# Re-sizing of the expert-phase SBUF rings and prefetch depths, with the output scatter issued earlier on POOL

A Trainium2 kernel in raw Bass for eight cores, reviewed for correctness before it was run.

## The reference

~~~python
import numpy as np
import jax
import jax.numpy as jnp
def _softmax(x, axis=-1):
    return jax.nn.softmax(x, axis=axis)
def _gelu(x):
    return jax.nn.gelu(x, approximate=True)
def _silu(x):
    return jax.nn.silu(x)
def _sigmoid(x):
    return jax.nn.sigmoid(x)
def _layernorm(x, axis=-1, eps=1e-5):
    m = jnp.mean(x, axis=axis, keepdims=True)
    v = jnp.var(x, axis=axis, keepdims=True)
    return (x - m) / jnp.sqrt(v + eps)
def _scatter_add(tgt, idx, src, axis=0):
    return tgt.at[idx].add(src)
def _segment_sum(src, seg, n):
    return jax.ops.segment_sum(src, seg, n)
kernel_name = 'mk_seq_postln_d1_jaxref_1024_1dc81e'
def setup_inputs(seed: int = 0):
    np.random.seed(seed)
    _w = jnp.asarray
    def _L0_attn_setup():
        import jax, jax.numpy as jnp
        import numpy as np
        N_HEADS = 16
        CHUNK = 128
        def _phi(x):
            return jax.nn.elu(x) + 1.0
        key = jax.random.key(seed)
        ks = jax.random.split(key, 5)
        d = 1024
        scale = (2.0 / (d + d)) ** 0.5
        W = lambda k: jax.random.normal(k, (d, d), jnp.float32) * scale
        return {'x': jax.random.normal(ks[0], (4, 4096, d), jnp.float32), 'Wq': W(ks[1]), 'bq': jnp.zeros((d,), jnp.float32), 'Wk': W(ks[2]), 'bk': jnp.zeros((d,), jnp.float32), 'Wv': W(ks[3]), 'bv': jnp.zeros((d,), jnp.float32), 'Wo': W(ks[4]), 'bo': jnp.zeros((d,), jnp.float32)}
    _L0_attn_in = _L0_attn_setup()
    def _L0_ffn_setup():
        import jax, jax.numpy as jnp
        import numpy as np
        TOP_K = 2
        key = jax.random.key(seed)
        k1, k2, k3 = jax.random.split(key, 3)
        B, S, H, E = (4, 2048, 1024, 8)
        x = jax.random.normal(k1, (B, S, H), dtype=jnp.float32)
        gate_w = jax.random.normal(k2, (E, H), dtype=jnp.float32) / np.sqrt(H)
        gate_b = jnp.zeros((E,), dtype=jnp.float32)
        expert_w = jax.random.normal(k3, (E, H, H), dtype=jnp.float32) / np.sqrt(H)
        expert_b = jnp.zeros((E, H), dtype=jnp.float32)
        return {'x': x, 'gate_w': gate_w, 'gate_b': gate_b, 'expert_w': expert_w, 'expert_b': expert_b}
    _L0_ffn_in = _L0_ffn_setup()
    _d = {
        "L0_attn_x": _L0_attn_in["x"],
        "L0_attn_Wq": _L0_attn_in["Wq"],
        "L0_attn_bq": _L0_attn_in["bq"],
        "L0_attn_Wk": _L0_attn_in["Wk"],
        "L0_attn_bk": _L0_attn_in["bk"],
        "L0_attn_Wv": _L0_attn_in["Wv"],
        "L0_attn_bv": _L0_attn_in["bv"],
        "L0_attn_Wo": _L0_attn_in["Wo"],
        "L0_attn_bo": _L0_attn_in["bo"],
        "L0_ffn_gate_w": _L0_ffn_in["gate_w"],
        "L0_ffn_gate_b": _L0_ffn_in["gate_b"],
        "L0_ffn_expert_w": _L0_ffn_in["expert_w"],
        "L0_ffn_expert_b": _L0_ffn_in["expert_b"],
    }
    _x0 = _d["L0_attn_x"]
    _d["L0_attn_x"] = jax.random.normal(jax.random.fold_in(jax.random.key(seed), 1), (8, 4096, 1024), dtype=_x0.dtype)
    del _x0
    return _d
def reference(L0_attn_x, L0_attn_Wq, L0_attn_bq, L0_attn_Wk, L0_attn_bk, L0_attn_Wv, L0_attn_bv, L0_attn_Wo, L0_attn_bo, L0_ffn_gate_w, L0_ffn_gate_b, L0_ffn_expert_w, L0_ffn_expert_b):
    def _L0_attn_ref(x, Wq, bq, Wk, bk, Wv, bv, Wo, bo):
        import jax, jax.numpy as jnp
        import numpy as np
        N_HEADS = 16
        CHUNK = 128
        def _phi(x):
            return jax.nn.elu(x) + 1.0
        b, s, dm = x.shape
        h = N_HEADS
        d = dm // h
        def proj(W, bias):
            y = x @ W.T + bias
            return y.reshape(b, s, h, d).transpose(0, 2, 1, 3).reshape(b * h, s, d)
        q = _phi(proj(Wq, bq))
        k = _phi(proj(Wk, bk))
        v = proj(Wv, bv)
        C = CHUNK
        n = s // C
        to_chunks = lambda t: t.reshape(b * h, n, C, d).transpose(1, 0, 2, 3)
        qc, kc, vc = (to_chunks(q), to_chunks(k), to_chunks(v))
        mask = jnp.tril(jnp.ones((C, C), bool))
        def step(carry, inp):
            S, z = carry
            qi, ki, vi = inp
            scores = jnp.einsum('bqd,bkd->bqk', qi, ki)
            scores = jnp.where(mask, scores, jnp.zeros((), scores.dtype))
            num = jnp.einsum('bqk,bkd->bqd', scores, vi) + jnp.einsum('bqd,bde->bqe', qi, S)
            kcum = jnp.cumsum(ki, axis=1) + z[:, None, :]
            den = jnp.sum(qi * kcum, axis=-1, keepdims=True)
            out = num / den
            S2 = S + jnp.einsum('bkd,bke->bde', ki, vi)
            z2 = z + ki.sum(axis=1)
            return ((S2, z2), out)
        init = (jnp.zeros((b * h, d, d), x.dtype), jnp.zeros((b * h, d), x.dtype))
        _, outs = jax.lax.scan(step, init, (qc, kc, vc))
        out = outs.transpose(1, 0, 2, 3).reshape(b, h, s, d).transpose(0, 2, 1, 3).reshape(b, s, dm)
        return out @ Wo.T + bo
    def _L0_ffn_ref(x, gate_w, gate_b, expert_w, expert_b):
        import jax, jax.numpy as jnp
        import numpy as np
        TOP_K = 2
        gates = jax.nn.softmax(jnp.einsum('bsh,eh->bse', x, gate_w) + gate_b, axis=-1)
        top_gates, top_idx = jax.lax.top_k(gates, TOP_K)
        expert_out = jnp.einsum('bsh,eoh->bseo', x, expert_w) + expert_b
        selected = jnp.take_along_axis(expert_out, top_idx[..., None], axis=2)
        return (selected * top_gates[..., None]).sum(axis=2)
    x = L0_attn_x
    x = _layernorm(x + _L0_attn_ref(x, L0_attn_Wq, L0_attn_bq, L0_attn_Wk, L0_attn_bk, L0_attn_Wv, L0_attn_bv, L0_attn_Wo, L0_attn_bo), axis=-1)
    x = _layernorm(x + _L0_ffn_ref(x, L0_ffn_gate_w, L0_ffn_gate_b, L0_ffn_expert_w, L0_ffn_expert_b), axis=-1)
    return x
~~~

## The kernel before

This version passed the check below.

Parts that the change does not touch are left out, as marked.

~~~python
import numpy as np
from contextlib import ExitStack
import concourse.bass as bass
import concourse.mybir as mybir
from concourse.bass_utils import run_bass_kernel_spmd
F32 = mybir.dt.float32
BF16 = mybir.dt.bfloat16
I32 = mybir.dt.int32
U32 = mybir.dt.uint32
AF = mybir.ActivationFunctionType
ALU = mybir.AluOpType
AX = mybir.AxisListType
S = 4096
DM = 1024
NE = 8
KB = 8
NCH = 32
NSC = 8
CAP = 4096
NROW = NE * CAP + 128
NT = 39
NDYN = 31
FW = 1048
F_TOK, F_POS, F_GATE = 1040, 1041, 1043
BW = 1056
OOB = 1 << 20
EPS = 1e-5
W_AT = 16512
ORDER = [0, 1, 2, 4, 5, 6, 3, 7]
C_TRI, C_IOTA, C_B16, C_B32, C_P, C_T1 = 0, 128, 144, 160, 176, 177
C_BQ, C_BK, C_BV, C_GB, C_GW, C_TOK = 178, 186, 194, 202, 210, 274
C_N = 306
class Streams:
    def __init__(self, nc, es):
        self.nc = nc
        self.es = es
        self.q = {k: [] for k in ("PE", "DVE", "ACT", "POOL", "SP")}
        self.sem = {}
        self.seen = {k: {} for k in self.q}
    def _sem(self, name):
        if name not in self.sem:
            self.sem[name] = [self.es.enter_context(self.nc.semaphore(name)), 0]
        return self.sem[name]
    def wait(self, eng, *toks):
        for tok in toks:
            if tok is None or tok[1] <= 0:
                continue
            name, val = tok
            if self.seen[eng].get(name, 0) >= val:
                continue
            self.seen[eng][name] = val
            h = self._sem(name)[0]
            self.q[eng].append(lambda e, h=h, v=val: e.wait_ge(h, v))
    def op(self, eng, fn, inc=None, k=1):
        if inc is None:
            self.q[eng].append(fn)
            return None
        s = self._sem(inc)
        s[1] += k
        h = s[0]
        self.q[eng].append(lambda e, fn=fn, h=h, k=k: fn(e).then_inc(h, k))
        return (inc, s[1])
    def last(self, name):
        return (name, self._sem(name)[1])
def build():
    nc = bass.Bass("TRN2", target_bir_lowering=False)
    ext = lambda n, sh, d=F32: nc.dram_tensor(n, sh, d, kind="ExternalInput").ap()
    dx = ext("x", [S, DM])
    dxt = ext("xt", [NSC, 128, KB, 512])
    dw = [ext(n, [128, KB, DM]) for n in ("wq", "wk", "wv", "wo")]
    dew = ext("ew", [NE, 128, KB, DM])
    deb = ext("eb", [NE, DM])
    dbo = ext("bo", [128, DM])
    dcb = ext("cb", [128, C_N])
    dcc = ext("cc", [128, 256])
    dout = nc.dram_tensor("out", [S, DM], F32, kind="ExternalOutput").ap()
    drm = lambda n, sh, d: nc.dram_tensor(n, sh, d, kind="Internal").ap()
    escr = drm("escr", [NE, 128, KB * DM], BF16)
    xs = drm("xs", [NROW, BW], BF16)
    xfd = drm("xfd", [NROW, FW], F32)
    y2d = drm("y2d", [S, DM], F32)
    es = ExitStack()
    sb = lambda n, sh, d: es.enter_context(nc.sbuf_tensor(n, sh, d))
    W = [sb(f"W{k}", [128, 8 * DM], BF16) for k in range(KB)]
    wcol = lambda m, k, c0, n: W[k][:, m * DM + c0: m * DM + c0 + n]
    xt = [[wcol(4, k, j * 512, 512) for k in range(KB)] for j in range(2)]
    qt = [[wcol(5, f, j * 512, 512) for f in range(KB)] for j in range(2)]
    kt = [[wcol(6, f, j * 512, 512) for f in range(KB)] for j in range(2)]
    msc = [[wcol(7, 2 * j + hf, 0, 1024) for hf in range(2)] for j in range(2)]
    attn = [wcol(7, 4 + j, 0, 1024) for j in range(2)]
    attnT = [wcol(7, 6 + j, 0, 1024) for j in range(2)]
    AR = sb("AR", [128, 18144], F32)
    ar_at = [0]
    def area(n, d=F32):
        per = 1 if d == F32 else 2
        lo = ar_at[0] * per
        ar_at[0] += n // per
        return (AR[:] if d == F32 else AR[:].bitcast(d))[:, lo:lo + n]
    vext_t = area(8320, BF16)
    vext = lambda j, c: vext_t[:, j * 4160 + c * 1040: j * 4160 + (c + 1) * 1040]
    tmp = area(2048)
    x0c = [area(1024) for j in range(2)]
    ktm = [area(1024, BF16) for j in range(2)]
    x1b = [area(BW, BF16) for j in range(3)]
    x1T = [area(1024, BF16) for j in range(2)]
    cbc = area(1024)
    S_b = [area(1040, BF16) for j in range(2)]
    xf = [area(FW) for j in range(4)][::-1]
    padt = xf[3]
    ar_end = ar_at[0]
    ar_at[0] = 0
    NXT, NXF, NY = 7, 6, 6
    xTb = [area(1024, BF16) for j in range(NXT)]
    XF = [area(FW) for j in range(NXF)]
    Y = [area(1024) for j in range(NY)]
    xb = [area(1040, BF16) for j in range(2)]
    assert ar_end == 18144 and ar_at[0] <= ar_end - FW
    S_f = sb("S_f", [128, 520], F32)
    cb = sb("cbs", [128, C_N], F32)
    id_b = sb("id_b", [128, 128], BF16)
    stri_b = sb("stri_b", [128, 128], BF16)
    ones_b = sb("ones_b", [128, 128], BF16)
    gw_b = sb("gw_b", [128, 64], BF16)
    eb16 = sb("eb16", [16, 1024], BF16)
    tok_i = sb("tok_i", [128, 32], I32)
    acc16 = [sb(f"acc16{j}", [128, 16], BF16) for j in range(2)]
    lnst = [sb(f"lnst{j}", [128, 12], F32) for j in range(3)]
    mnv = [sb(f"mnv{j}", [128, 2], F32) for j in range(3)]
    rstd = [sb(f"rstd{j}", [128, 1], F32) for j in range(3)]
    nmr = [sb(f"nmr{j}", [128, 1], F32) for j in range(3)]
    epst = sb("epst", [128, 1], F32)
    nht = sb("nht", [128, 1], F32)
    rden = [sb(f"rden{j}", [128, 16], F32) for j in range(2)]
    lg = [sb(f"lg{j}", [128, 8], F32) for j in range(2)]
    ngm = [sb(f"ngm{j}", [128, 1], F32) for j in range(2)]
    eg = [sb(f"eg{j}", [128, 8], F32) for j in range(2)]
    sg = [sb(f"sg{j}", [128, 1], F32) for j in range(2)]
    rg = [sb(f"rg{j}", [128, 1], F32) for j in range(2)]
    t8 = [sb(f"t8{j}", [128, 8], F32) for j in range(2)]
    ix8 = [sb(f"ix8{j}", [128, 8], U32) for j in range(2)]
    ixf = [sb(f"ixf{j}", [128, 2], F32) for j in range(2)]
    oh = [sb(f"oh{j}", [128, 16], BF16) for j in range(2)]
    pr = [sb(f"pr{j}", [128, 16], F32) for j in range(2)]
    wT = [sb(f"wT{j}", [16, 128], BF16) for j in range(2)]
    st16 = lambda i: S_f[:, i * 16:(i + 1) * 16]
    st16i = lambda i: S_f[:].bitcast(I32)[:, i * 16:(i + 1) * 16]
    nf, cum, le, len_, pp, pidx = [st16(i) for i in range(6)]
    ni, nx, up, pad_i = [st16i(i) for i in range(6, 10)]
    ecol, scol = S_f[:, 160:162], S_f[:, 162:164]
    tab = S_f[:].bitcast(I32)[:, 164:168]
    PS = es.enter_context(nc.psum_tensor("PS", [128, 4096], F32))
    PSB = PS[:].bitcast(BF16)
    bank = lambda b, n=512: PS[:, b * 512: b * 512 + n]
    bankb = lambda b: PSB[:, b * 1024:(b + 1) * 1024]
    Q = Streams(nc, es)
    bfree = {b: [] for b in range(8)}
    ring = [0]
    def take():
        b = 4 + ring[0] % 4
        ring[0] += 1
        Q.wait("PE", *bfree[b])
        return b
    def dma(eng, sem, out, in_):
        return Q.op(eng, lambda e: e.dma_start(out, in_), inc=sem, k=16)
    limits = {}
    def limit(e, n):
        if n not in limits:
            r = e.alloc_register(f"limit{n}")
            e.reg_mov(r, n)
            limits[n] = r
        return limits[n]
    def scatter(sem, out, idx, in_, last):
        return Q.op("POOL", lambda e: e.indirect_dma_start(
            out=out, out_offset=bass.IndirectOffsetOnAxis(ap=idx, axis=0),
            in_=in_, in_offset=None, bounds_check=limit(e, last), oob_is_err=False),
            inc=sem, k=16)
    def gather(sem, out, in_, idx, last):
        return Q.op("POOL", lambda e: e.indirect_dma_start(
            out=out, out_offset=None, in_=in_,
            in_offset=bass.IndirectOffsetOnAxis(ap=idx, axis=0),
            bounds_check=limit(e, last), oob_is_err=False), inc=sem, k=16)
    v_cb = dma("SP", "dcb", cb[:], dcb)
    v_bo = dma("SP", "dbo", cbc, dbo)
    dma("POOL", "dcc", id_b[:], dcc[:, 0:128])
    v_cc = dma("POOL", "dcc", stri_b[:], dcc[:, 128:256])
    first = [None] * KB
    for k in range(KB):
        dma("POOL", f"dq{k}", xt[0][k], dxt[0, :, k, :])
        first[k] = dma("POOL", f"dq{k}", wcol(0, k, 0, DM), dw[0][:, k, :])
    wk_tok, wv_tok = [], []
    for k in range(KB):
        wk_tok.append(dma("POOL", f"dk{k}", wcol(1, k, 0, DM), dw[1][:, k, :]))
    for k in range(KB):
        wv_tok.append(dma("POOL", f"dv{k}", wcol(2, k, 0, DM), dw[2][:, k, :]))
    xt_tok = {}
    def load_xt(s, free):
        Q.wait("POOL", *free)
        j = s % 2
        for k in range(KB):
            xt_tok[s] = dma("POOL", f"dxt{j}", xt[j][k], dxt[s, :, k, :])
    load_xt(1, [])
    for k in range(KB):
        wo_tok = dma("POOL", "dwo", wcol(3, k, 0, DM), dw[3][:, k, :])
    dma("POOL", "deb", eb16[0:8, :], deb)
    v_eb = dma("POOL", "deb", eb16[8:16, :], deb)
    Q.op("DVE", lambda e: e.memset(vext_t, 1.0), inc="cdv")
    Q.op("DVE", lambda e: e.memset(S_f[:], 0.0), inc="cdv")
    Q.op("DVE", lambda e: e.memset(S_b[0], 0.0), inc="cdv")
    Q.op("DVE", lambda e: e.memset(S_b[1], 0.0), inc="cdv")
    Q.op("DVE", lambda e: e.memset(ones_b[:], 1.0), inc="cdv")
    Q.op("DVE", lambda e: e.memset(epst[:], EPS), inc="cdv")
    Q.op("DVE", lambda e: e.memset(nht[:], -0.5), inc="cdv")
    def make_pad(tile):
        v0 = Q.op("DVE", lambda e: e.memset(tile, 0.0), inc="cdv")
        Q.wait("DVE", v0)
        Q.op("DVE", lambda e: e.memset(tile.bitcast(I32)[:, 512:513], OOB), inc="cdv")
        return Q.op("DVE", lambda e: e.memset(
            tile.bitcast(I32)[:, F_TOK:F_TOK + 1], OOB), inc="cdv")
    v_pad = make_pad(padt)
    for j in range(3):
        v_pad = Q.op("DVE", lambda e, j=j: e.memset(x1b[j][:, 1024:BW], 0.0), inc="cdv")
        v_pad = Q.op("DVE", lambda e, j=j: e.memset(xf[j][:, 1024:FW], 0.0), inc="cdv")
    Q.wait("DVE", v_cb)
    Q.op("DVE", lambda e: e.tensor_copy(gw_b[:], cb[:, C_GW:C_GW + 64]), inc="cdv")
    Q.op("DVE", lambda e: e.tensor_copy(tok_i[:], cb[:, C_TOK:C_TOK + 32]), inc="cdv")
    v_const = Q.op("DVE", lambda e: e.tensor_copy(
        acc16[0][:], cb[:, C_B32:C_B32 + 16]), inc="cdv")
    v_bvb = Q.op("DVE", lambda e: e.tensor_copy(
        x1b[0][:, 0:1024].rearrange("p (k m) -> p k m", m=128),
        cb[:, C_BV:C_BV + 8].unsqueeze(2).broadcast_to([128, 8, 128])), inc="cdv")
    acc_tok = [v_const, None]
    Q.wait("ACT", v_cb)
    Q.wait("PE", v_const, v_cc)
    Q.wait("ACT", v_const)
    Q.wait("POOL", v_const)
    zb0 = padt.bitcast(BF16)[:, 0:BW]
    ini_tok = [None]
    def init_rows(e_i, after):
        r = slice(e_i * CAP, e_i * CAP + 128)
        Q.wait("SP", v_pad, after)
        dma("SP", "dini", xs[r, :], zb0)
        ini_tok[0] = dma("SP", "dini", xfd[r, :], padt)
        xf_free[3] = [ini_tok[0]]
    qt_tok = [[None] * KB, [None] * KB]
    kt_tok = [[None] * KB, [None] * KB]
    qt_free = [[], []]
    kt_free = [[], []]
    v_tok = [[[None, None] for _ in range(4)] for _ in range(2)]
    v_free = [[[] for _ in range(4)] for _ in range(2)]
    et_free = [None, None]
    et_n = [0]
    unit_done = {}
    def unit_mm(s, u, b, k):
        j = s % 2
        if u < 16:
            m, f = u // 8, u % 8
            lt = wcol(m, k, f * 128, 128)
            rh = xt[j][k]
        else:
            c, hh = (u - 16) // 2, u % 2
            lt = xt[j][k][:, c * 128:(c + 1) * 128]
            rh = wcol(2, k, hh * 512, 512)
        return Q.op("PE", lambda e: e.matmul(bank(b), lt, rh, start=(k == 0),
                                             stop=(k == KB - 1)),
                    inc="cpe" if k == KB - 1 else None)
    def unit_out(s, u, b, vpe):
        j = s % 2
        unit_done[(s, u)] = vpe
        if u < 16:
            m, f = u // 8, u % 8
            dst = (qt, kt)[m][j][f]
            bc = cb[:, (C_BQ, C_BK)[m] + f:(C_BQ, C_BK)[m] + f + 1]
            i = et_n[0] % 2
            et_n[0] += 1
            e1 = tmp[:, i * 1024:i * 1024 + 512]
            e2 = tmp[:, i * 1024 + 512:(i + 1) * 1024]
            Q.wait("ACT", vpe, et_free[i])
            Q.op("ACT", lambda e: e.activation(e1, bank(b), AF.Exp, bias=bc), inc="cac")
            va = Q.op("ACT", lambda e: e.activation(e2, bank(b), AF.Relu, bias=bc),
                      inc="cac")
            bfree[b] = [va]
            Q.wait("DVE", va, *(qt_free, kt_free)[m][j])
            vd = Q.op("DVE", lambda e: e.scalar_tensor_tensor(
                dst, e1, 1.0, e2, ALU.min, ALU.add), inc="cdv")
            et_free[i] = vd
            (qt_tok, kt_tok)[m][j][f] = vd
        else:
            c, hh = (u - 16) // 2, u % 2
            dst = vext(j, c)[:, hh * 520:(hh + 1) * 520].rearrange(
                "p (h w) -> p h w", w=65)[:, :, 0:64]
            Q.wait("ACT", vpe, *v_free[j][c])
            va = Q.op("ACT", lambda e: e.activation(
                dst, bank(b).rearrange("p (h w) -> p h w", w=64), AF.Copy), inc="cac")
            bfree[b] = [va]
            v_tok[j][c][hh] = va
    def unit(s, u):
        b = take()
        if u == 0:
            Q.wait("PE", xt_tok[s])
        vpe = None
        for k in range(KB):
            vpe = unit_mm(s, u, b, k)
        unit_out(s, u, b, vpe)
    for grp, toks, n in ((0, first, 8), (1, wk_tok, 8), (2, wv_tok, 2)):
        done = [None] * 8
        for k in range(KB):
            Q.wait("PE", toks[k])
            for i in range(n):
                if k == 0:
                    Q.wait("PE", *bfree[i])
                done[i] = unit_mm(0, grp * 8 + i, i, k)
        for i in range(n):
# ... lines 313 to 551 left out
    def stage_top2(g):
# ... lines 553 to 563 left out
        Q.wait("DVE", vf, *oh_free[j])
        vo = Q.op("DVE", lambda e: e.tensor_tensor(
            oh[j][:].rearrange("p (l e) -> p l e", e=8),
            cb[:, C_IOTA:C_IOTA + 16].rearrange("p (l e) -> p l e", e=8),
            ixf[j][:].unsqueeze(2).broadcast_to([128, 2, 8]), ALU.is_equal), inc="cdv")
        oh_tok[g] = vo
        Q.wait("DVE", vo)
        fac_tok[g] = Q.op("DVE", lambda e: e.tensor_tensor(
            xf[x][:, 1024:1040].rearrange("p (l e) -> p l e", e=8),
# ... lines 573 to 668 left out
            stage_kt(g)
            stage_scores(g)
        if g < 2:
            for e_i in range(5 * g, min(5 * g + 5, NE + 1)):
                init_rows(e_i, msc_tok[g % 2][1])
        nxt()
        if on(3):
            stage_rank(g - 3)
        if on(1):
            stage_attnT(g - 1)
        nxt()
        if on(2):
            stage_x1T(g - 2)
        if on(3):
            stage_scatter(g - 3)
        if on(0) and g > 0:
            add_x0(g)
        if on(0):
            stage_numden(g)
        nxt()
        if on(0) and g < NCH - 1:
            stage_state(g)
        if on(1):
            stage_oproj(g - 1)
        if g == 0:
            make_c()
        nxt()
        if on(2):
            stage_gate(g - 2)
        nxt()
        nxt()
        if on(0) and c == 2 and s + 2 < NSC:
            load_xt(s + 2, [unit_done[(s, 23)]])
        if g == 0:
            preset_x0(0)
            add_x0(0)
        if g + 1 < NCH:
            preset_x0(g + 1)
        if on(0) and g >= 2:
            cast_expert(3)
        if g == NCH - 2:
            wqk_done = unit_done[(NSC - 1, 15)]
            wv_done = unit_done[(NSC - 1, 23)]
    assert cast_n[0] == NE * KB
    w_tok = {}
    def load_w(e_i):
        for k in range(KB):
            w_tok[e_i] = dma("SP", f"dw{e_i}", wcol(e_i, k, 0, DM),
                             escr[e_i, :, k * 1024:(k + 1) * 1024])
    b = take()
    Q.wait("PE", acc_tok[NCH % 2])
    vt = Q.op("PE", lambda e: e.matmul(bank(b, 16), ones_b[:], acc16[NCH % 2][:],
                                       start=True, stop=True), inc="cpe")
    def dve(fn, *toks):
        Q.wait("DVE", *toks)
        return Q.op("DVE", fn, inc="cdv")
    Q.wait("DVE", *sb_tok[NCH - 2])
    P1 = cb[:, C_P:C_P + 1]
    B16 = cb[:, C_B16:C_B16 + 16]
    v3 = lambda t_: t_.rearrange("p (l e) -> p l e", e=8)
    v = dve(lambda e: e.tensor_tensor(nf, bank(b, 16), B16, ALU.subtract), vt)
    bfree[b] = [v]
    v_nf = v
    v = dve(lambda e: e.tensor_scalar(ni, nf, 1.0, -1.0, ALU.max, op1=ALU.add), v)
    v = dve(lambda e: e.tensor_scalar(nx, ni, 7, None, ALU.arith_shift_right), v)
    v_nx = v
    v = dve(lambda e: e.tensor_copy(v3(cum)[:, :, 0:1], v3(nx)[:, :, 0:1]), v)
    for i in range(1, 8):
        v = dve(lambda e, i=i: e.tensor_tensor(
            v3(cum)[:, :, i:i + 1], v3(cum)[:, :, i - 1:i], v3(nx)[:, :, i:i + 1],
            ALU.add), v)
    v = dve(lambda e: e.tensor_scalar(le, cum, P1, None, ALU.is_le), v)
    v1 = dve(lambda e: e.tensor_reduce(ecol, v3(le), AX.X, ALU.add), v)
    v = dve(lambda e: e.tensor_tensor(len_, le, nx, ALU.mult), v)
    v = dve(lambda e: e.tensor_reduce(scol, v3(len_), AX.X, ALU.add), v)
    v = dve(lambda e: e.tensor_scalar(
        scol, scol, -128.0, cb[:, C_T1:C_T1 + 1], ALU.mult, op1=ALU.add), v)
    v = dve(lambda e: e.scalar_tensor_tensor(
        scol, ecol, float(CAP), scol, ALU.mult, ALU.add), v, v1)
    dve(lambda e: e.tensor_scalar(tab[:, 0:2], scol, float(NE * CAP), None, ALU.min), v)
    v_tab = dve(lambda e: e.tensor_scalar(
        tab[:, 2:4], ecol, 7.0, float(DM), ALU.min, op1=ALU.mult), v1)
    v = dve(lambda e: e.tensor_scalar(up, nf, 127.0, None, ALU.add), v_nf)
    v = dve(lambda e: e.tensor_scalar(
        up, up, 7, 7, ALU.arith_shift_right, op1=ALU.logical_shift_left), v)
    v1 = dve(lambda e: e.tensor_scalar(pp, nf, P1, None, ALU.add), v_nf)
    v = dve(lambda e: e.tensor_tensor(pidx, pp, up, ALU.is_ge), v, v1)
    v1 = dve(lambda e: e.tensor_tensor(pp, pp, B16, ALU.add), v)
    v = dve(lambda e: e.scalar_tensor_tensor(
        pidx, nf, 128.0, pidx, ALU.is_lt, ALU.add), v)
    v_pi = dve(lambda e: e.scalar_tensor_tensor(
        pad_i, pidx, float(OOB), pp, ALU.mult, ALU.add), v, v1)
    Q.wait("DVE", *xf_free[0])
    v_pad = make_pad(xf[0])
    Q.wait("POOL", v_pi, v_pad)
    zb = xf[0].bitcast(BF16)[:, 0:BW]
    for e_i in range(NE):
        v_padn = scatter("dpn", xs, pad_i[:, 8 + e_i:9 + e_i], zb, NE * CAP - 1)
    for e_i in range(NE):
        v_padf = scatter("dpf", xfd, pad_i[:, e_i:e_i + 1], xf[0], NE * CAP - 1)
    v_cast = Q.last("des")
    Q.wait("SP", v_cast, wqk_done)
    for e_i in (0, 1):
        load_w(e_i)
    Q.wait("SP", wv_done)
    for e_i in (2, 4):
        load_w(e_i)
    endA = Q.last("cpe")
    Q.wait("SP", endA, Q.last("cac"), Q.last("cdv"))
    for e_i in (5, 6, 3, 7):
        load_w(e_i)
    tk = [ix8[j][:].bitcast(I32)[:, i:i + 1] for j in range(2) for i in range(3)]
    for name in ("dsb0", "dsb1", "dsb2", "dini", "dsf0", "dsf1", "dsf2",
                 "dsf3"):
        Q.wait("SP", Q.last(name))
    Q.wait("SP", endA, Q.last("cpl"))
    Q.wait("ACT", endA, Q.last("cpl"), Q.last("cdv"))
    xT_free = [[] for _ in range(NXT)]
    pair_free = {i: bfree[2 * i] + bfree[2 * i + 1] for i in range(4)}
    names = [0]
    def value(e, ap, top):
        names[0] += 1
        r = e.alloc_register(f"v{names[0]}")
        e.reg_load(r, ap)
        return e.snap(r, donate=True, min_val=0, max_val=top)
    def drop(e, exprs):
        vals = e.get_value_cache()
        for x in exprs:
            e.free_register(vals.lookup(x).val)
    def at_row(e, t, col, width, size, fn, start=0):
        if t < 8:
            r = ORDER[t] * CAP
            return fn(slice(r, r + 128))
        v = value(e, tab[t - 8:t - 7, col:col + 1], NE * CAP)
        ins = fn(bass.ds(v, 128))
        x = v * width + start if start else v * width
        drop(e, [x * size, x] + ([v * width] if start else []) + [v])
        return ins
    ring_of = lambda t, lst: (t if lst else t + NT) % NXT
    xT_tok = {}
    def expert_mm(t, lst, pi):
        i = ring_of(t, lst)
        Q.wait("PE", *pair_free[pi])
        Q.wait("PE", xT_tok[(t, lst)])
        if lst == 1:
            if t < 8:
                Q.wait("PE", w_tok[ORDER[t]])
        else:
            Q.wait("PE", wT_tok[t])
        if t >= 8:
            Q.wait("PE", v_tab)
        def run(e):
            v = None
            if t >= 8:
                v = value(e, tab[t - 8:t - 7, 2 + lst:3 + lst], 7 * DM)
            mm = None
            for hh in range(0 if lst else 2):
                e.matmul(bank(2 * pi + hh), wT[t % 2][:], eb16[:, hh * 512:hh * 512 + 512],
                         start=True, stop=False)
            for c in range(16):
                k, hh = c // 2, c % 2
                w = (wcol(ORDER[t], k, hh * 512, 512) if t < 8 else
                     W[k][:, bass.ds(v + hh * 512 if hh else v, 512)])
                mm = e.matmul(bank(2 * pi + hh), xTb[i][:, k * 128:(k + 1) * 128], w,
                              start=(lst == 1 and k == 0), stop=(k == KB - 1))
                if t >= 8:
                    x = v + 512 if hh else v
                    drop(e, [x * 2 + (W_AT + k * 16384)])
            if t >= 8:
                drop(e, [(v + 512) * 2, v + 512, v * 2, v])
            return mm
        vpe = Q.op("PE", run, inc="cpe")
        xT_free[i] = [vpe]
        return vpe
    y2_tok = [None] * NY
    tk_tok, tk_free = {}, [[] for _ in range(NY)]
    def load_second(t):
        i = ring_of(t, 1)
        Q.wait("SP", *xT_free[i])
        if t >= 8:
            Q.wait("SP", v_tab, v_padn)
        xT_tok[(t, 1)] = Q.op("SP", lambda e: at_row(
            e, t, 1, BW, 2, lambda rows: e.dma_start_transpose(
                xTb[i].rearrange("p (k m) -> p k m", m=128), xs[rows, 0:1024])),
            inc=f"dT{i}", k=16)
        n = t % NY
        Q.wait("SP", *tk_free[n])
        tk_tok[t] = Q.op("SP", lambda e: at_row(
            e, t, 1, BW // 2, 4, lambda rows: e.dma_start(
                tk[n], xs.bitcast(I32)[rows, 512:513],
                allow_slow_non_contiguous=True), 512), inc=f"dtk{n}", k=16)
    xf_tok, xf_out = {}, [None] * NXF
    def load_first(t):
        i = t % NXF
        Q.wait("SP", xf_out[i])
        if t >= 8:
            Q.wait("SP", v_tab, v_padf)
        xf_tok[t] = Q.op("SP", lambda e: at_row(
            e, t, 0, FW, 4, lambda rows: e.dma_start(XF[i], xfd[rows, :])),
            inc=f"df{i}", k=16)
    AHEAD, AHEADF = 5, 4
    for t in range(AHEAD):
        load_second(t)
    for t in range(NT):
        if t + AHEAD < NT:
            load_second(t + AHEAD)
        elif t + AHEAD - NT < AHEADF:
            load_first(t + AHEAD - NT)
        pi, i = t % 4, t % NY
        vpe = expert_mm(t, 1, pi)
        Q.wait("ACT", vpe, y2_tok[i])
        va = Q.op("ACT", lambda e, pi=pi, i=i: e.activation(
            Y[i], PS[:, pi * 1024:(pi + 1) * 1024], AF.Copy), inc="cac")
        pair_free[pi] = [va]
        Q.wait("POOL", va, tk_tok[t])
        y2_tok[i] = scatter(f"dy{i}", y2d, tk[i], Y[i], S - 1)
        tk_free[i] = [y2_tok[i]]
    g_tok, g_free = {}, [None] * NY
    Q.wait("POOL", *y2_tok)
    xb_tok, xb_free = {}, [None, None]
    wT_tok = {}
    tb_free = pair_free[3]
    def gather_y2(t):
        i = t % NY
        Q.wait("POOL", xf_tok[t], g_free[i])
        g_tok[t] = gather(f"dg{i}", Y[i], y2d,
                          XF[t % NXF].bitcast(I32)[:, F_TOK:F_TOK + 1], S - 1)
    def cast_first(t):
        j = t % 2
        Q.wait("ACT", xf_tok[t], xb_free[j])
        xb_tok[t] = Q.op("ACT", lambda e: e.activation(
            xb[j], XF[t % NXF][:, 0:1040], AF.Copy), inc="cac")
    def turn_first(t):
        nonlocal tb_free
        j, i = t % 2, ring_of(t, 0)
        Q.wait("PE", xb_tok[t], *tb_free)
        Q.op("PE", lambda e: e.transpose(bankb(7)[0:16, 0:128], xb[j][:, 1024:1040], Id))
        for k in range(KB):
            vpe = Q.op("PE", lambda e, k=k: e.transpose(
                bankb(6)[:, k * 128:(k + 1) * 128], xb[j][:, k * 128:(k + 1) * 128], Id),
                inc="cpe" if k == KB - 1 else None)
        xb_free[j] = vpe
        Q.wait("ACT", vpe, *xT_free[i])
        xT_tok[(t, 0)] = Q.op("ACT", lambda e: e.activation(
            xTb[i], bankb(6), AF.Copy), inc="cac")
        Q.wait("DVE", vpe, *xT_free[ring_of(t - 2, 0)])
        wT_tok[t] = Q.op("DVE", lambda e: e.tensor_copy(
            wT[j][:], bankb(7)[0:16, 0:128]), inc="cdv")
        tb_free = [xT_tok[(t, 0)], wT_tok[t]]
    def put_out(t, vo):
        i = t % NXF
        Q.wait("POOL", vo)
        xf_out[i] = scatter(f"do{i}", dout, XF[i].bitcast(I32)[:, F_TOK:F_TOK + 1],
                            XF[i][:, 0:1024], S - 1)
    st_free = [None] * 3
    Q.wait("PE", v_eb)
    for t in range(3):
        gather_y2(t)
    cast_first(0)
    cast_first(1)
    turn_first(0)
    vn = None
    for t in range(NT + 1):
        if t + AHEADF < NT:
            load_first(t + AHEADF)
        if t + 3 < NT:
            gather_y2(t + 3)
        if t + 1 < NT:
            turn_first(t + 1)
        if t + 2 < NT:
            cast_first(t + 2)
        if t > 0:
            x, val = (t - 1) % 3, XF[(t - 1) % NXF][:, 0:1024]
            Q.wait("ACT", vn)
            vo = Q.op("ACT", lambda e, x=x, val=val: e.activation(
                val, val, AF.Identity, bias=nmr[x][:, 0:1], scale=rstd[x][:, 0:1]),
                inc="cac")
            st_free[x] = vo
        if t == NT:
            put_out(t - 1, vo)
            break
        pi, i, j, x = t % 3, t % NXF, t % NY, t % 3
        val = XF[i][:, 0:1024]
        vpe = expert_mm(t, 0, pi)
        Q.wait("DVE", g_tok[t], xf_tok[t], xb_tok[t])
        v1 = Q.op("DVE", lambda e, i=i, j=j, val=val: e.scalar_tensor_tensor(
            val, Y[j], XF[i][:, F_GATE + 1:F_GATE + 2], val, ALU.mult, ALU.add), inc="cdv")
        g_free[j] = v1
        Q.wait("DVE", vpe, v1)
        v2 = Q.op("DVE", lambda e, i=i, pi=pi, val=val: e.scalar_tensor_tensor(
            val, PS[:, pi * 1024:(pi + 1) * 1024], XF[i][:, F_GATE:F_GATE + 1], val,
            ALU.mult, ALU.add), inc="cdv")
        pair_free[pi] = [v2]
        Q.wait("DVE", v2, st_free[x])
        for hh in range(2):
            vb = Q.op("DVE", lambda e, i=i, x=x, hh=hh: e.bn_stats(
                lnst[x][:, hh * 6:(hh + 1) * 6], XF[i][:, hh * 512:(hh + 1) * 512]),
                inc="cdv")
        Q.wait("DVE", vb)
        va = Q.op("DVE", lambda e, x=x: e.bn_aggr(mnv[x][:], lnst[x][:]), inc="cdv")
        Q.wait("POOL", va, st_free[x])
        ve = Q.op("POOL", lambda e, x=x: e.tensor_tensor(
            rstd[x][:], mnv[x][:, 1:2], epst[:], ALU.add), inc="cpl")
        Q.wait("POOL", ve)
        vr = Q.op("POOL", lambda e, x=x: e.tensor_tensor(
            rstd[x][:], rstd[x][:], nht[:], ALU.pow), inc="cpl")
        Q.wait("POOL", vr)
        vn = Q.op("POOL", lambda e, x=x: e.tensor_scalar(
            nmr[x][:], mnv[x][:, 0:1], rstd[x][:, 0:1], -1.0, ALU.mult, op1=ALU.mult),
            inc="cpl")
        if t > 0:
            put_out(t - 1, vo)
    for i in range(NXF):
        Q.wait("POOL", Q.last(f"do{i}"))
    with nc.Block() as block:
        @block.tensor
        def _(eng):
            for f in Q.q["PE"]:
                f(eng)
        @block.vector
        def _(eng):
            for f in Q.q["DVE"]:
                f(eng)
        @block.scalar
        def _(eng):
            for f in Q.q["ACT"]:
                f(eng)
        @block.gpsimd
        def _(eng):
            for f in Q.q["POOL"]:
                f(eng)
        @block.sync
        def _(eng):
            for f in Q.q["SP"]:
                f(eng)
    es.close()
    return nc
def _prep_shared(inputs):
    f = np.float32
    a = lambda n: np.asarray(inputs[n], f)
    blk = lambda w: np.ascontiguousarray(w.T.reshape(KB, 128, DM).transpose(1, 0, 2))
    ew = a("L0_ffn_expert_w")
    cb = np.zeros((128, C_N), f)
    p = np.arange(128)
    cb[:, C_TRI:C_TRI + 128] = np.triu(np.ones((128, 128)))
    cb[:, C_IOTA:C_IOTA + 16] = np.tile(np.arange(8), 2)
    cb[:, C_B16:C_B16 + 16] = np.tile(np.arange(8) * CAP, 2)
    cb[:, C_B32:C_B32 + 16] = np.tile(np.arange(8) * (CAP // 128), 2)
    cb[:, C_P] = p
    cb[:, C_T1] = 128 * (p + 1)
    cb[:, C_BQ:C_BQ + 8] = a("L0_attn_bq").reshape(KB, 128).T
    cb[:, C_BK:C_BK + 8] = a("L0_attn_bk").reshape(KB, 128).T
    cb[:, C_BV:C_BV + 8] = a("L0_attn_bv").reshape(KB, 128).T
    cb[:, C_GB:C_GB + 8] = a("L0_ffn_gate_b")[None, :]
    cb[:, C_GW:C_GW + 64] = a("L0_ffn_gate_w").T.reshape(KB, 128, NE).transpose(
        1, 0, 2).reshape(128, 64)
    cb[:, C_TOK:C_TOK + 32] = np.arange(S).reshape(32, 128).T
    return {
        "wq": blk(a("L0_attn_Wq")), "wk": blk(a("L0_attn_Wk")),
        "wv": blk(a("L0_attn_Wv")), "wo": blk(a("L0_attn_Wo")),
        "ew": np.stack([blk(ew[i]) for i in range(NE)]),
        "eb": np.ascontiguousarray(a("L0_ffn_expert_b")),
        "bo": np.ascontiguousarray(np.broadcast_to(a("L0_attn_bo"), (128, DM))),
        "cb": cb,
        "cc": np.concatenate([np.eye(128, dtype=f),
                              np.triu(np.ones((128, 128), f), 1)], axis=1),
    }
def kernel(**inputs):
    x = np.asarray(inputs["L0_attn_x"], np.float32)
    sh = _prep_shared(inputs)
    nc = build()
    in_maps = []
    for i in range(8):
        m = dict(sh)
        m["x"] = np.ascontiguousarray(x[i])
        m["xt"] = np.ascontiguousarray(
            x[i].T.reshape(KB, 128, NSC, 512).transpose(2, 1, 0, 3))
        in_maps.append(m)
    res = run_bass_kernel_spmd(nc, in_maps, core_ids=list(range(8)))
    return np.stack([res.results[i]["out"] for i in range(8)], axis=0)
~~~

## The change

The change divides the expert-phase space in `AR` differently: six transposed-input slots, eight first-choice row slots and four `Y` slots, in place of 7, 6 and 6. The first-choice rows can then be prefetched six tiles ahead instead of four, with one extra `load_first` issued between the two passes. `put_out` moves to directly after the normalising activation, so POOL starts the output scatter before the next tile's layernorm arithmetic. The aim is to hide more DMA latency in the second pass.

~~~diff
--- before.py
+++ after.py
@@ -108,9 +108,9 @@
     xf = [area(FW) for j in range(4)][::-1]
     padt = xf[3]
     ar_end = ar_at[0]
     ar_at[0] = 0
-    NXT, NXF, NY = 7, 6, 6
+    NXT, NXF, NY = 6, 8, 4
     xTb = [area(1024, BF16) for j in range(NXT)]
     XF = [area(FW) for j in range(NXF)]
     Y = [area(1024) for j in range(NY)]
     xb = [area(1040, BF16) for j in range(2)]
@@ -865,9 +865,9 @@
             Q.wait("SP", v_tab, v_padf)
         xf_tok[t] = Q.op("SP", lambda e: at_row(
             e, t, 0, FW, 4, lambda rows: e.dma_start(XF[i], xfd[rows, :])),
             inc=f"df{i}", k=16)
-    AHEAD, AHEADF = 5, 4
+    AHEAD, AHEADF = 5, 6
     for t in range(AHEAD):
         load_second(t)
     for t in range(NT):
         if t + AHEAD < NT:
@@ -882,8 +882,10 @@
         pair_free[pi] = [va]
         Q.wait("POOL", va, tk_tok[t])
         y2_tok[i] = scatter(f"dy{i}", y2d, tk[i], Y[i], S - 1)
         tk_free[i] = [y2_tok[i]]
+    for t in range(AHEAD, AHEADF):
+        load_first(t)
     g_tok, g_free = {}, [None] * NY
     Q.wait("POOL", *y2_tok)
     xb_tok, xb_free = {}, [None, None]
     wT_tok = {}
@@ -943,10 +945,10 @@
             vo = Q.op("ACT", lambda e, x=x, val=val: e.activation(
                 val, val, AF.Identity, bias=nmr[x][:, 0:1], scale=rstd[x][:, 0:1]),
                 inc="cac")
             st_free[x] = vo
+            put_out(t - 1, vo)
         if t == NT:
-            put_out(t - 1, vo)
             break
         pi, i, j, x = t % 3, t % NXF, t % NY, t % 3
         val = XF[i][:, 0:1024]
         vpe = expert_mm(t, 0, pi)
@@ -975,10 +977,8 @@
         Q.wait("POOL", vr)
         vn = Q.op("POOL", lambda e, x=x: e.tensor_scalar(
             nmr[x][:], mnv[x][:, 0:1], rstd[x][:, 0:1], -1.0, ALU.mult, op1=ALU.mult),
             inc="cpl")
-        if t > 0:
-            put_out(t - 1, vo)
     for i in range(NXF):
         Q.wait("POOL", Q.last(f"do{i}"))
     with nc.Block() as block:
         @block.tensor
~~~

## The check

The check is the build for the chip, then a run in the instruction-level simulator with its race detector on. The run must end, and the outputs must be finite and agree with the reference within bounds. The ways it can end:

A. it passes
B. a data race: two accesses to the same memory (SBUF, PSUM or DRAM) that nothing orders, a PSUM bank conflict among them
C. a semaphore race: a wait that different increments can meet, or an increment or clear that is not ordered with a wait and can change what the wait sees
D. deadlock or hang: instructions wait on each other for ever, whether the build finds the cycle, the simulator stops, or the run times out
E. NaN or inf turns up in an output or on the way
F. wrong values: finite, but they differ from the reference by more than the check allows
G. a read of memory that was never written or still holds another tile's data, or an access out of bounds
H. the build refuses the kernel: no space, an operand or instruction that the hardware rules do not allow, or a check of the builder such as low-precision accumulation
I. the chip stops the program with an error

## The review, before the run

**Space.** The new layout takes 6·512 + 8·1048 + 4·1024 + 2·520 = 16592 words. The assert allows 18144 − 1048 = 17096, so it passes and `xf[0]`, the pad source, stays untouched. The regions now overlap other phase-A buffers. SP waits for `endA`, `cac`, `cdv`, `cpl`, `dsb*`, `dini` and `dsf*` before its first load. ACT's writes to `Y` and `xb` follow from SP loads. Safe.

**xTb, NXT = 6, AHEAD = 5.** At trip t, `load_second(t + 5)` takes slot (t−1)%6. `xT_free` there holds `expert_mm(t-1)`, already emitted. In the first-choice pass `ring_of` continues at 39%6 = 3, last used by tile 33. The `wT` guard through `ring_of(t - 2, 0)` still names the right matmul. Safe.

**XF, NXF = 8, AHEADF = 6.** The first loop issues `load_first(0..4)` at t = 34..38. The new loop adds tile 5, and the main loop continues from 6. `load_first(t + 6)` reuses the slot of tile t−2, whose `put_out` was emitted in trip t−1. Each `df` semaphore has one DMA in flight. Safe.

**Y in the gather pass, NY = 4.** `gather_y2(t + 3)` takes slot (t−1)%4, guarded by `g_free` = `v1` of trip t−1. Initial gathers follow `Q.wait("POOL", *y2_tok)`. Safe.

**Earlier put_out.** POOL now waits for `vo(t-1)` before `ve(t)`. `vo(t-1)` needs `vn(t-1)`, which is earlier in POOL's queue. The ACT work ahead of it needs PE transposes and SP loads that do not depend on `ve(t)`. There is no cycle.

**Y in the second-choice pass.** ACT waits on `y2_tok[i]`, the scatter four tiles earlier, before rewriting `Y[i]`. Safe.

**tk, the token-index columns.** This place deserves the least trust. `load_second` also fills `tk[n]` with `n = t % NY`, so its ring shrank from 6 to 4 along with `Y`. These loads still run `AHEAD` = 5 tiles ahead.

The prologue `for t in range(AHEAD): load_second(t)` issues tiles 0 to 4. Tile 0 writes `tk[0]` on `dtk0` and tile 4 has n = 4%4 = 0, so it writes `tk[0]` on `dtk0` too. The guard is `Q.wait("SP", *tk_free[n])`, but `tk_free[0]` is still `[]`, because it is filled only after the scatter of tile 0 is emitted. No instruction orders the two writes.

The steady state has the same fault. At trip t, `load_second(t + 5)` uses slot (t+1)%4. `tk_free` there names the scatter of tile t−3, while the slot holds the unread indices of tile t+1. With NY = 6 the slot was (t−1)%6 and the guard named exactly its last reader.

Both index DMAs come from SP. The Trainium skill page "DMA: Bandwidth & Descriptors" says that sharing an issuing engine or queue does not order two DMAs; only a wait on the completion semaphore does. So tile 4's write to `tk[0]` is unordered against tile 0's write. It is also unordered against the POOL scatter `scatter(f"dy{i}", y2d, tk[i], Y[i], S - 1)`, which waits on `dtk0` only for ≥ 16.

A second consequence is on the semaphore. With two DMAs in flight on `dtk0`, their partial increments can together reach 16. The write overlap comes earlier, when SP issues tile 4, before POOL reaches that wait. Without a detector, tile 0's rows would be scattered to tile 4's tokens and the values would be wrong.

No wait here forms a loop, and all operand shapes are unchanged. `tk` still has six entries, so indexing stays in range.

Chances: A 3%, B 75%, C 15%, D 1%, E 1%, F 3%, G 1%, H 1%, I 0%.

Forecast: B

## The result

The version failed with a data race.

~~~text
RaceCondition: Single-core race (core 0)
WRITE(ix80) without proper synchronization with prior op WRITE(ix80) that updates dtk0 to 16, but this WRITE only waited on dtk0 >= 0. Both are SDMA packets (numbered per (queue, engine) ring, over the whole run, in the order their producers registered them): prior is packets on HWDGE queue of SP (qSPDynamicHW) engines 0,1,2,3,4,5,6,7,8,9,10,11,12,13,14,15 (#117 on engine 0); current is packets on HWDGE queue of SP (qSPDynamicHW) engines 0,1,2,3,4,5,6,7,8,9,10,11,12,13,14,15 (#125 on engine 0): same ring (engine 0), but no packet from #117 up to (not including) #125 carries DMB or WB, and a bi [cut]
Prior Instruction I-15230 :  SP DMACopy out=[dt.int32@ix80_set:[[8, 128], [1, 1]]] in=[dt.int32@xs_set+512:[[528, 128], [1, 1]]] queue=qSPDynamicHW mode=Copy oob_is_err=True cce_op=AluOpType.bypass single_packet=False ant_dge_precooked=True  update:S[dtk0]+=16
Current Instruction I-15238 :  SP DMACopy out=[dt.int32@ix80_set:[[8, 128], [1, 1]]] in=[dt.int32@xs_set+10813952:[[528, 128], [1, 1]]] queue=qSPDynamicHW mode=Copy oob_is_err=True cce_op=AluOpType.bypass single_packet=False ant_dge_precooked=True  update:S[dtk0]+=16
~~~

## The repair

A later version passed the same check. Against the failing version:

~~~diff
--- before.py
+++ after.py
@@ -835,29 +835,29 @@
                     x = v + 512 if hh else v
                     drop(e, [x * 2 + (W_AT + k * 16384)])
             if t >= 8:
                 drop(e, [(v + 512) * 2, v + 512, v * 2, v])
             return mm
         vpe = Q.op("PE", run, inc="cpe")
         xT_free[i] = [vpe]
         return vpe
     y2_tok = [None] * NY
-    tk_tok, tk_free = {}, [[] for _ in range(NY)]
+    tk_tok, tk_free = {}, [[] for _ in tk]
     def load_second(t):
         i = ring_of(t, 1)
         Q.wait("SP", *xT_free[i])
         if t >= 8:
             Q.wait("SP", v_tab, v_padn)
         xT_tok[(t, 1)] = Q.op("SP", lambda e: at_row(
             e, t, 1, BW, 2, lambda rows: e.dma_start_transpose(
                 xTb[i].rearrange("p (k m) -> p k m", m=128), xs[rows, 0:1024])),
             inc=f"dT{i}", k=16)
-        n = t % NY
+        n = t % len(tk)
         Q.wait("SP", *tk_free[n])
         tk_tok[t] = Q.op("SP", lambda e: at_row(
             e, t, 1, BW // 2, 4, lambda rows: e.dma_start(
                 tk[n], xs.bitcast(I32)[rows, 512:513],
                 allow_slow_non_contiguous=True), 512), inc=f"dtk{n}", k=16)
     xf_tok, xf_out = {}, [None] * NXF
     def load_first(t):
         i = t % NXF
         Q.wait("SP", xf_out[i])
@@ -875,20 +875,20 @@
         elif t + AHEAD - NT < AHEADF:
             load_first(t + AHEAD - NT)
         pi, i = t % 4, t % NY
         vpe = expert_mm(t, 1, pi)
         Q.wait("ACT", vpe, y2_tok[i])
         va = Q.op("ACT", lambda e, pi=pi, i=i: e.activation(
             Y[i], PS[:, pi * 1024:(pi + 1) * 1024], AF.Copy), inc="cac")
         pair_free[pi] = [va]
         Q.wait("POOL", va, tk_tok[t])
-        y2_tok[i] = scatter(f"dy{i}", y2d, tk[i], Y[i], S - 1)
-        tk_free[i] = [y2_tok[i]]
+        y2_tok[i] = scatter(f"dy{i}", y2d, tk[t % len(tk)], Y[i], S - 1)
+        tk_free[t % len(tk)] = [y2_tok[i]]
     for t in range(AHEAD, AHEADF):
         load_first(t)
     g_tok, g_free = {}, [None] * NY
     Q.wait("POOL", *y2_tok)
     xb_tok, xb_free = {}, [None, None]
     wT_tok = {}
     tb_free = pair_free[3]
     def gather_y2(t):
         i = t % NY
~~~

## Which parts matter

Each of these was run through the same check:

- only the part of the repair at lines 844 to 844 (from `tk_tok, tk_free = {}, [[] for _ in range(NY)]`) of the failing version: failed with a data race, as before
- only the part of the repair at lines 854 to 854 (from `n = t % NY`) of the failing version: was refused by the build ("IndexError: list index out of range /   line 1039, in kernel: nc = build() /   line 871, in build: load_second(t)")
- only the part of the repair at lines 884 to 885 (from `y2_tok[i] = scatter(f"dy{i}", y2d, tk[i], Y[i], S - 1)`) of the failing version: was refused by the build ("IndexError: list assignment index out of range /   line 1039, in kernel: nc = build() /   line 885, in build: tk_free[t % len(tk)] = [y2_tok[i]]")
- the repair without its part at lines 844 to 844 (from `tk_tok, tk_free = {}, [[] for _ in range(NY)]`) of the failing version: was refused by the build ("IndexError: list index out of range /   line 1039, in kernel: nc = build() /   line 871, in build: load_second(t)")
- the repair without its part at lines 854 to 854 (from `n = t % NY`) of the failing version: failed with a data race, as before
- the repair without its part at lines 884 to 885 (from `y2_tok[i] = scatter(f"dy{i}", y2d, tk[i], Y[i], S - 1)`) of the failing version: failed with a data race ("RaceCondition: Single-core race (core 0) / READ(ix80) without proper synchronization with prior op WRITE(ix80) that updates dtk0 to 32, but this READ only waited on dtk0 >= 16. The prior op is SDMA packets on HWDGE queue of SP (qSPDynamicHW) engines 0,1,2,3,4,5,6,7,8,9,10,11,12,13,14,15 (#129 on engine 0). / Prior Instruction I-15244 :  SP DMACopy out=[dt.int32@ix80_set:[[8, 128], [1, 1]]] in=[dt.int32@xs_set+6488576:[[528, 128], [1, 1]]] queue=qSPDynamicHW mode=Copy oob_is_err=True cce_op=AluOpType.bypass single_packet=False ant_dge_precooked=True  upda")

## Why

**The fault.** `tk` holds six index columns: `tk = [ix8[j][:].bitcast(I32)[:, i:i + 1] for j in range(2) for i in range(3)]`. The code does not step through them by their own number. It uses `n = t % NY` in `load_second` and `tk[i]` with `i = t % NY` in the scatter, and it sizes `tk_free` by `NY`. `NY` is also the number of `Y` slots. When the change set `NY` to 4, it cut the `tk` ring to four as well, while `AHEAD` stayed at 5.

**Order of events.** The prologue `for t in range(AHEAD): load_second(t)` emits tiles 0 to 4 before any scatter that reads `tk` exists. Tile 0 writes `tk[0]`, which is column 0 of `ix80`, and raises `dtk0` to 16. Tile 4 has n = 4 % 4 = 0, so it writes the same column. Its only guard is `Q.wait("SP", *tk_free[n])`, and `tk_free[0]` is still the empty list. Hence "this WRITE only waited on dtk0 >= 0".

The message's source offsets confirm the pair. In int32 words a row of `xs` is 528 long. Tile 0 starts at row 0, giving 0 + 512 = 512. Tile 4 starts at row ORDER[4]·CAP = 5·4096 = 20480, giving 20480·528 + 512 = 10813952. Both numbers are printed. Both DMAs are on SP's queue, and the detector does not accept that as an order.

The pattern continues past the prologue. At trip t, `load_second(t + 5)` takes slot (t + 1) % 4. The last scatter recorded there is tile t − 3's, or none before trip 3, while the slot holds tile t + 1's indices, which are still unread. The run stopped before showing this.

**The repair.** It gives `tk` its own modulus, `len(tk)` = 6, in three places. Tile 4 now has its own slot. At trip t, `load_second(t + 5)` takes slot (t − 1) % 6, and for t ≥ 1 `tk_free` there holds tile t − 1's scatter, the slot's last reader. That scatter itself waited for its index load, so the new write follows both the old write and the old read. This is a cure: a real completion wait now covers each reuse.

The runs show that the three parts stand together:

- **Line 854** moves the write. Without it the race stays as before. Alone it gives an IndexError: tile 4's n is 4 and `tk_free` has four entries.
- **Line 844** lengthens `tk_free`. Alone it leaves the race. Without it, line 871, the prologue call, raises the same IndexError.
- **Lines 884 to 885** move the read and its record. Alone they fail at line 885, which trip 4 is the first to reach with index 4. Without them there is a new race: the printed write has offset 6488576 = 12288·528 + 512, and row 12288 is 3·CAP. That is tile 6, since ORDER[6] = 3, loading `tk[0]`. The racing read's instruction is cut off. By the code it is trip 4's scatter, still reading `tk[4 % 4]` after a wait that covers `dtk4` and not tile 6's load.

**Not involved.** `NXT` = 6, `NXF` = 8, `NY` = 4 for `Y`, `AHEADF` = 6, the extra `load_first` loop and the earlier `put_out` all remain in the version that passed.

**Not settled.** No run shows what values the failing version would give with the detector off. Lowering `AHEAD` to 3 would also make `tk_free` name the last reader under `NY` = 4; not run.

## On a chip

It would very likely do harm: tile 4's indices can land in `tk[0]` before tile 0's scatter reads that column, so tile 0's rows would go to the wrong tokens of `y2d` and the output would be wrong without any error. This rests on the code and on the Trainium skill's page "DMA: Bandwidth & Descriptors", which says that one queue does not order two DMAs and that two DMAs in flight on one semaphore can meet a wait early; no chip run is shown.

## The review in hindsight

The forecast and the cause were both right. The deciding step was to ask which other buffers are indexed by the changed constant: "`load_second` also fills `tk[n]` with `n = t % NY`, so its ring shrank from 6 to 4 along with `Y`". The review then compared the new ring length with the unchanged `AHEAD` and worked out the prologue: "tile 4 has n = 4%4 = 0, so it writes `tk[0]` on `dtk0` too", with `tk_free[0]` still empty. Those are the two writes that the tool printed.

It also placed the failure in time correctly, putting the write overlap before the semaphore wait on POOL and so choosing B over C. The rings it closed as safe (`xTb`, `XF`, `Y`) and the earlier `put_out` all stayed unchanged in the version that passed. No real flaw shows.

## What to carry to other kernels

When a ring-size constant changes, search for every index, free list and semaphore name that uses it, since one constant may govern a buffer that did not need to change. For each such ring, compare the slot count with the prefetch depth, and check that the free list at issue time names the last reader of that very slot, starting with the prologue, where the lists are still empty. Where the free list is indexed by the slot number, write, read and free record must use the same modulus, and the free list must be at least as long as that modulus: each partial repair here gave either an IndexError or a race. Two DMAs from one issuing engine are not ordered by their shared queue when the later one writes or reads bytes that the earlier one writes.
